# A change to a kernel

A Trainium2 kernel in raw Bass. Each change is traced through the code before it is run; then its result is given, and at the end why.

## The inputs

The reference program's inputs, by name, type and shape:

~~~text
x: float32 [4, 256, 256]
itok_BxS_13_99985: int32 [4, 256]
ctx_2048: float32 [4, 256, 256]
L0_ffn_gate_cp: float32 [2033]
L0_ffn_up_cp: float32 [2033]
L0_ffn_down_cp: float32 [2033]
L1_xattn_Wq: float32 [256, 256]
L1_xattn_bq: float32 [256]
L1_xattn_Wkv: float32 [256, 512]
L1_xattn_bkv: float32 [512]
L1_xattn_Wp: float32 [256, 256]
L1_xattn_bp: float32 [256]
L1_ffn_sw1: float32 [128, 256]
L1_ffn_swg: float32 [128, 256]
L1_ffn_sw2: float32 [256, 128]
L1_ffn_rw1: float32 [16, 128, 64]
L1_ffn_rwg: float32 [16, 128, 64]
L1_ffn_rw2: float32 [16, 64, 128]
L1_ffn_Wg: float32 [16, 256]
L1_ffn_Wdown: float32 [64, 256]
L1_ffn_Wup: float32 [256, 64]
L1_ffn_biases: float32 [16]
~~~

## The kernel

This version passes the check below. Parts that the changes do not touch are left out, as marked.

~~~python
import math
from contextlib import ExitStack
import numpy as np
import concourse.bass as bass
from concourse import mybir
FP32, FP32R, BF16 = mybir.dt.float32, mybir.dt.float32r, mybir.dt.bfloat16
I32, U16, U8 = mybir.dt.int32, mybir.dt.uint16, mybir.dt.uint8
ACT, ALU, AX = mybir.ActivationFunctionType, mybir.AluOpType, mybir.AxisListType
P = 128
T, D = 1024, 256
NT, NK = T // P, D // P
HALF = 512
NE0 = 4
VOCAB = 12500
INTER = 1024
NC = INTER // P
NCP = int(INTER * D / 128.9)
HEADS, HD = 16, 16
NE, LAT, HID, TOPK = 16, 64, 128, 8
RSCALE = 2.5
EPS = 1e-5
MAGIC = 12582912.0
RING = 4
def spline_tables():
# ... lines 25 to 29 left out
    first = 127 * (i // 64) + 2 * (i % 64)
# ... lines 31 to 40 left out
    u16 = np.tile(u, (4, 1)).astype(np.float32)
    high = round_12(u16)
    low = round_12((np.tile(u, (4, 1)) - high).astype(np.float32))
    stacked = np.zeros((P, P), np.float32)
    stacked[0:16], stacked[16:32], stacked[32:48], stacked[48:64] = high, low, high, low
    upper = (seg - (first[:, None, None] - 1 + np.arange(2)[None, :, None])).transpose(2, 1, 0)
    assert upper.min() == 0 and upper.max() == 1
    table = np.tile(a.reshape(16, 4, INTER), (4, 1, 1)).astype(np.float32)
    return table, stacked, upper.astype(np.int32)
def round_12(x):
    b = x.view(np.uint32).astype(np.uint64)
    b = (b + 0x7FF + ((b >> 12) & 1)) & 0xFFFFF000
    return b.astype(np.uint32).view(np.float32)
class Chain:
    def __init__(self, eng, sem):
        self.eng, self.sem, self.n, self.loop = eng, sem, 0, 0
    def mark(self, ins):
        ins.then_inc(self.sem, 1)
        self.n += 1
    def wait(self):
        self.eng.wait_ge(self.sem, self.loop + self.n)
    def link(self, ins):
        self.mark(ins)
        self.wait()
def schedule():
    order = [("norm", 0, n) for n in range(4)]
    order += [("z", j) for j in range(3)] + [("spline", 0)]
    for j in range(16):
        if j + 3 < 16:
            order.append(("z", j + 3))
        order.append(("y", j))
        if 1 + j < 12:
            order.append(("spline", 1 + j))
    order += [("key", n) for n in range(4)] + [("value", n) for n in range(4)]
# ... lines 75 to 86 left out
BANKS = {"spline": 2, "gu": 2, "y": 0}
ORDER = schedule()
# ... lines 89 to 94 left out
KV = range(FIRST[("key", 0)], FIRST[("key", 0)] + 8)
ATTENTION = ORDER.index(("query", 3)) + 1
def drained(n):
    return n + 1 if n < KV[0] else n + 1 - len(KV)
def build(nc, x, ident, ctx_t, tok, cpw, table, stacked, upper, wq, bq, wkv, bkv, bv_t, wp, bp,
          sw1_t, swg_t, sw2_t, rw1_t, rwg_t, rw2_t, wg_t, wdown_t, wup_t, biases, out):
    x_v = x.rearrange("(t p) d -> p t d", p=P)
    out_v = out.rearrange("(t p) d -> p t d", p=P)
    wrow = nc.dram_tensor("router_rows", (NE, T), FP32, kind="Internal").ap()
    es = ExitStack()
    with es:
        limit = nc.sbuf_usable_end
        at = {"": (nc.sbuf_base + 63) // 64 * 64}
        def place(region, name, shape, dt):
            size = int(np.prod(shape[1:])) * {FP32: 4, FP32R: 4, I32: 4, BF16: 2, U16: 2, U8: 1}[dt]
            offset = at[region]
            at[region] = offset + (size + 63) // 64 * 64
            assert at[region] <= limit, (name, at[region], limit)
            return nc.alloc_sbuf_tensor_at(name, shape, dt, offset=offset)
        def sem(name):
            return es.enter_context(nc.semaphore(name))
        X = place("", "X", [P, NT, D], FP32)
# ... lines 117 to 121 left out
        NH = 3
# ... lines 123 to 175 left out
        xk = [place("B", f"xk{n}", [P, NT, P], BF16) for n in range(2)]
        qT = [place("B", f"qT{n}", [P, T], BF16) for n in range(2)]
        kT = [place("B", f"kT{n}", [P, T], BF16) for n in range(2)]
        pu = [place("B", f"pu{n}", [P, T], U16) for n in range(4)]
        pT = [place("B", f"pT{n}", [P, T], BF16) for n in range(4)]
        smax = [place("B", f"smax{n}", [P, 2], FP32) for n in range(4)]
        qsh = [place("B", f"qsh{n}", [P, NT], FP32) for n in range(2)]
        nqsh = [place("B", f"nqsh{n}", [P, NT], FP32) for n in range(2)]
        zsum = [place("B", f"zsum{n}", [P, NT], FP32) for n in range(2)]
        rz = [place("B", f"rz{n}", [P, NT], FP32) for n in range(2)]
        O = place("B", "O", [P, NT, D], FP32)
# ... lines 187 to 223 left out
        top8 = place("D", "top8", [P, NT, TOPK], FP32)
        psum8 = place("D", "psum8", [P, NT], FP32)
        wT = place("D", "wT", [NE, T], FP32)
        wb = [place("D", f"wb{n}", [P, T], FP32) for n in range(2)]
        sq = [place("D", f"sq{n}", [P, 2, HALF], FP32) for n in range(2)]
        hp = [place("D", f"hp{n}", [P, 2, HALF], FP32) for n in range(2)]
        eh = [place("D", f"eh{n}", [P, 2, HALF], FP32R) for n in range(2)]
        el = [place("D", f"el{n}", [P, 2, HALF], FP32R) for n in range(2)]
        (ah, sh_h), (al, sh_l), res = (hh[:, 0, :], hh[:, 1, :]), (hl[:, 0, :], hl[:, 1, :]), xn
        assert at["D"] <= at["B"], (at["D"], at["B"])
        psum = es.enter_context(nc.psum_tensor("psum", [P, 8, HALF], FP32))
        bank = [psum[:, n, :] for n in range(8)]
        scores = [psum[:, 2 * n:2 * n + 2, :].rearrange("p b k -> p (b k)") for n in range(2)]
        turned = [bank[4 + n].bitcast(BF16) for n in range(2)]
        mixed = [bank[6 + n][:, 0:P] for n in range(2)]
        S = {n: sem(n) for n in (
            "x_in", "ident_in", "identb", "ctx_in", "tok_in", "cp_in", "tab_in", "side_in", "wkv_in", "wq_in", "moe_in",
            "e1_in", "wrow_out", "wb_in0", "wb_in1", "stage_in", "stage_out", "out_done",
            "zeroed", "filled", "drained", "vec_own", "act_own", "summed", "residual",
            "variance", "std_ready", "norm_ready", "norm_high", "ctx_high", "ctx_low", "mask_ready",
            "activated", "masked", "high_ready", "low_ready",
            "control", "control_high", "control_low", "piece_raw", "piece_high", "piece_low",
            "kv_plain", "k_biased", "k_scales", "k_steps", "k_ready", "v_round", "wkv_high", "wkv_low",
            "wq_high", "wq_low", "bp_added", "q_ready", "built", "prepped", "qT_ready", "kT_ready",
            "scored", "maxed", "exped", "turn_done", "evac_v", "evac_a", "mix_done", "head_out",
            "o_high", "moe_high", "moe_low", "e1_low", "latent_high", "latent_low",
            "probs", "weights", "squared", "scaled", "expert_high", "expert_low", "expert_sum",
            "acc_high", "acc_low", "res_ready")}
        block = es.enter_context(nc.Block())
        def half(ap, n):
            return ap[:, n * HALF:(n + 1) * HALF]
        def plain(ap):
            return ap.bitcast(FP32) if ap.dtype == FP32R else ap
        def piece(k, high):
            m, c, h = k // 4, k // 2 % 2, k % 2
            raw = wraw[k % 2][:, :]
            if m < 2:
                return half((w3h if high else w3l)[m][:, c, :], h), raw
            return (dnh if high else dnl)[:, c::2, h * P:(h + 1) * P], raw.rearrange("p (x q) -> p q x", q=4)
        tile_slot = [[(1 + 9 * n + t + (t > 5)) % 2 for t in range(NT)] for n in range(2)]
        prep_slot = [0, 1]
        assert (1 + 6) % 2 == prep_slot[1] and (1 + 9 + 6) % 2 == prep_slot[0]
        PAIR_STEPS = 2 * (NT + 2)
        LOG255 = math.log(255.0)
        MOE_LOADS = 16 * 12
        @block.sync
        def _(sp):
            def load(dst, src, name):
                sp.dma_start(dst, src).then_inc(S[name], 16)
            def row(v, n):
                return v.rearrange("(a d) -> a d", a=1).broadcast_to((P, n))
            for n in range(2):
                load(X[:, 4 * n:4 * n + 4, :], x_v[:, 4 * n:4 * n + 4, :], "x_in")
            load(craw[:, :, :], ctx_t.rearrange("(k p) t -> p k t", p=P), "ctx_in")
# ... lines 278 to 309 left out
            def spread(e, n, first):
                if not first:
                    sp.wait_ge(S["scaled"], 2 * (e - 1))
                sp.dma_start(wb[n][:, :], wrow[bass.ds(e, 1), :].broadcast_to((P, T))).then_inc(S[f"wb_in{n}"], 16)
            spread(0, 0, True)
            spread(1, 1, True)
# ... lines 316 to 323 left out
        def _(pool):
# ... lines 325 to 331 left out
            def control(k):
                m, c, h = k // 4, k // 2 % 2, k % 2
                if k == 0:
                    pool.wait_ge(S["tab_in"], 32)
                if k % 4 == 0:
                    pool.wait_ge(S["cp_in"], 16 * (m + 1))
                for s in range(2):
                    n = 2 * k + s
                    if n >= 2:
                        pool.wait_ge(S["control_low"], n - 1)
                    pool.tensor_tensor(df[n % 2][:, :], half(tab[:, 2 * s + c, :], h),
                                       half(cps[:, c + s, :], h), ALU.mult).then_inc(S["control"], 1)
# ... lines 344 to 378 left out
            pool.memset(kparts[:, :, :, D:], 0.0).then_inc(S["zeroed"], 1)
            pool.memset(qs[:, :, HEADS:], 0.0).then_inc(S["zeroed"], 1)
            pool.memset(nqs[:, :, HEADS:], 0.0).then_inc(S["zeroed"], 1)
            pool.wait_ge(S["zeroed"], 13)
            pool.wait_ge(S["k_ready"], 3)
            pool.wait_ge(S["q_ready"], 4)
            def head(h, n, first):
                if not first:
                    pool.wait_ge(S["prepped"], h - 1)
                    pool.wait_ge(S["exped"], 8 * (h - 1))
                pool.tensor_copy(xq[n][:, :, 0:3 * HD].rearrange("p t (r d) -> p t r d", r=3),
                                 qint[:, :, bass.ds(h * HD, HD)].unsqueeze(2)
                                 .broadcast_to((P, NT, 3, HD))).then_inc(S["built"], 1)
                pool.tensor_copy(xk[n][:, :, 0:3 * HD].rearrange("p t (r d) -> p t r d", r=3),
                                 kparts[:, :, :, bass.ds(h * HD, HD)]).then_inc(S["built"], 1)
                pool.tensor_copy(qsh[n][:, :].unsqueeze(2), qs[:, :, bass.ds(h, 1)]).then_inc(S["built"], 1)
                pool.tensor_copy(nqsh[n][:, :].unsqueeze(2), nqs[:, :, bass.ds(h, 1)]).then_inc(S["built"], 1)
            head(0, 0, True)
            head(1, 1, True)
# ... lines 398 to 401 left out
            def low(dst_ap, raw, high, n, name):
                pool.wait_ge(S["moe_high"], n)
                pool.tensor_tensor(dst_ap, raw, plain(high), ALU.subtract).then_inc(S[name], 1)
# ... lines 405 to 423 left out
            def stage_in(e, n, first):
                if not first:
                    pool.wait_ge(S["filled"], MOE0 + 4 * (e - 1))
                pool.tensor_copy(e1s[n][:, :, :], plain(e1[:, bass.ds(e, 1), :, :].rearrange("p o a b -> p (o a) b")))\
                    .then_inc(S["stage_in"], 1)
            def stage_out(e, n, first):
                if not first:
                    pool.wait_ge(S["expert_sum"], e - 1)
                pool.tensor_copy(e2s[n][:, :, :], plain(e2[:, bass.ds(e, 1), :, :].rearrange("p o a b -> p (o a) b")))\
                    .then_inc(S["stage_out"], 1)
            def scale(e, i, n):
                pool.wait_ge(S[f"wb_in{n}"], 16 * (i + 1))
                for h in range(2):
                    pool.wait_ge(S["drained"], drained(MOE0) + 4 * e + 2 * h + 1)
                    pool.tensor_tensor(hp[n][:, h, :], hp[n][:, h, :], half(wb[n][:, :], h),
                                       ALU.mult).then_inc(S["scaled"], 1)
# ... lines 440 to 459 left out
        def _(act):
            def copy(o, i, name, **k):
                act.activation(o, i, ACT.Copy, **k).then_inc(S[name], 1)
            act.wait_ge(S["ctx_in"], 16)
# ... lines 464 to 466 left out
            def controls(k):
                for n in (2 * k, 2 * k + 1):
                    act.wait_ge(S["control"], n + 1)
                    if n >= 4:
                        act.wait_ge(S["filled"], FIRST[("spline", k - 2)] + 2)
                    copy(dst[n % 4][0:64, :], df[n % 2][:, :], "control_high")
            def product_done(j):
                return drained(FIRST[("z", j)] if j < 16 else FIRST[("gu", j)] + 1)
            def highs(j):
                act.wait_ge(S["drained"], product_done(j))
                if j >= NH:
                    act.wait_ge(S["low_ready"], j - NH + 1)
                    act.wait_ge(S["summed"], j - NH + 1)
                copy(ph[j % NH][:, :], prod[j % NH][:, :], "high_ready")
            def root(layer):
                act.wait_ge(S["variance"], layer + 1)
                if layer == 0:
                    act.wait_ge(S["zeroed"], 1)
                act.activation(std[:, :], mv[:, :, 1], ACT.Sqrt, bias=eps[:, :]).then_inc(S["std_ready"], 1)
            def gates(j, n, func):
                act.wait_ge(S["filled"], n + 1)
                if j >= NH:
                    act.wait_ge(S["drained"], product_done(j - NH))
                act.activation(gate_s[j % NH][:, :], bank[n % RING], func).then_inc(S["activated"], 1)
            def norm_highs(entry):
                n, q = FIRST[entry], entry[2]
                act.wait_ge(S["filled"], n + 1)
                copy(half(hh[:, q % 2, :], q // 2), bank[n % RING], "norm_high")
            root(0)
            controls(0)
            for entry in ORDER[:ATTENTION]:
                kind, n = entry[0], FIRST[entry]
                if kind == "norm":
                    layer, q = entry[1:]
                    if q == 0 and layer:
                        root(layer)
                        if layer == 2:
                            act.wait_ge(S["wq_in"], 32)
                            copy(wqh[:, :, :], wqraw[:, :, :], "wq_high")
                    norm_highs(entry)
                elif kind in ("z", "gu"):
                    j = entry[1]
                    gates(j, n, ACT.Silu)
                    if 0 < j < 16:
                        highs(j - 1)
                    if j >= 15:
                        highs(j)
                elif kind == "spline":
                    k = entry[1]
                    act.wait_ge(S["filled"], n + 1)
                    if k >= 2:
                        act.wait_ge(S["piece_low"], k - 1)
                    copy(wraw[k % 2][:, :], bank[n % RING], "piece_raw")
                    if k + 1 < 12:
                        controls(k + 1)
                    act.wait_ge(S["drained"], drained(n + 1))
                    if k == 8:
                        act.wait_ge(S["ctx_low"], 1)
                        act.wait_ge(S["wkv_low"], 1)
                        act.wait_ge(S["mask_ready"], 3)
                    copy(*piece(k, True), "piece_high")
                    if k == 2:
                        act.wait_ge(S["wkv_in"], 48)
                        copy(wkvh[:, :, :], wkvraw[:, :, :], "wkv_high")
                elif kind in ("key", "value"):
                    q = entry[1]
                    act.wait_ge(S["filled"], n + 1)
                    if kind == "key":
                        if q == 0:
                            act.wait_ge(S["control_low"], 24)
                            act.wait_ge(S["filled"], FIRST[("spline", 11)] + 2)
                        copy(kraw[:, 2 * q:2 * q + 2, :].rearrange("p t d -> p (t d)"), bank[n % RING], "kv_plain")
                    else:
                        act.activation(half(vt[:, q // 2, :], q % 2), bank[n % RING], ACT.Identity,
                                       bias=bv[:, q // 2:q // 2 + 1]).then_inc(S["kv_plain"], 1)
            act.wait_ge(S["moe_in"], MOE_LOADS)
            copy(wph[:, :, :], wpraw[:, :, :], "moe_high")
            copy(swh[:, :, :, :].rearrange("p k m n -> p (k m n)"), swraw[:, :, :, :].rearrange("p k m n -> p (k m n)"),
                 "moe_high")
            copy(s2h[:, :], s2raw[:, :], "moe_high")
            copy(wgh[:, :, :], wgraw[:, :, :], "moe_high")
            copy(wdh[:, :, :], wdraw[:, :, :], "moe_high")
            copy(wuh[:, :], wuraw[:, :], "moe_high")
            copy(e2[:, :, 0, :], e2raw[:, :, :], "moe_high")
            def key_turn(h, n):
                act.wait_ge(S["prepped"], h + 1)
                copy(kT[n][:, :], bank[2 * prep_slot[n] + 1].bitcast(BF16), "kT_ready")
            def head_scalar(h, n, first, g0):
                for t in range(NT):
                    g = g0 + t
                    if not (first and n == 0 and t < 4):
                        act.wait_ge(S["turn_done"], g - 3)
                    if t == 0 and not first:
                        act.wait_ge(S["head_out"], h - 1)
                    act.wait_ge(S["maxed"], g + 1)
                    act.activation(pu[t % 4][:, :], scores[tile_slot[n][t]], ACT.Exp, bias=smax[t % 4][:, 1:2],
                                   scale=qsh[n][:, t:t + 1], accum_out=zsum[n][:, t:t + 1]).then_inc(S["exped"], 1)
                    if t == 5:
                        key_turn(h + 1, 1 - n)
                    if t % 2 == 0 and not (first and n == 0 and t == 0):
                        evac_scalar(g - 1, (t - 1) % 8, first and n == 0 and t < 5)
            def evac_scalar(g, t, fresh):
                act.wait_ge(S["turn_done"], g + 1)
                if not fresh:
                    act.wait_ge(S["mix_done"], g - 3)
                copy(pT[t % 4][:, :], turned[t % 2].bitcast(U16), "evac_a")
            act.wait_ge(S["prepped"], 1)
            copy(kT[0][:, :], bank[1].bitcast(BF16), "kT_ready")
            head_scalar(0, 0, True, 0)
            act.wait_ge(S["e1_in"], 64)
            for g in range(4):
                copy(e1[:, 4 * g:4 * g + 4, :, :].rearrange("p e m n -> p (e m n)"),
                     e1raw[:, 4 * g:4 * g + 4, :, :].rearrange("p e m n -> p (e m n)"), "moe_high")
            head_scalar(1, 1, True, 8)
            with act.Fori(1, HEADS // 2) as i:
                head_scalar(2 * i, 0, False, 16 * i)
                head_scalar(2 * i + 1, 1, False, 16 * i + 8)
            evac_scalar(8 * HEADS - 1, 7, False)
            for q in range(4):
                n = FIRST[("oturn", q)]
                act.wait_ge(S["filled"], n + 1)
                copy(half(hh[:, q % 2, :], q // 2), bank[n % RING], "o_high", scale=sv[:, q % 2:q % 2 + 1])
            root(3)
            for q in range(4):
                norm_highs(("norm", 3, q))
            act.wait_ge(S["built"], 4 * (HEADS + 1))
            for q in range(2):
                n = FIRST[("latent", q)]
                act.wait_ge(S["filled"], n + 1)
                copy(half(xlh[:, :], q), bank[n % RING], "latent_high")
            n = FIRST[("router", 0)]
            act.wait_ge(S["filled"], n + 1)
# ... lines 599 to 606 left out
            for q in range(2):
                act.wait_ge(S["drained"], drained(FIRST[("gu", 32 + q)] + 1))
                copy(half(sh_h, q), prod[(32 + q) % NH][:, :], "high_ready")
            def rectify(e, n, first):
                for h in range(2):
                    act.wait_ge(S["filled"], MOE0 + 4 * e + 2 * h + 1)
                    if not first:
                        act.wait_ge(S["drained"], drained(MOE0) + 4 * (e - 2) + 2 * h + 1)
                    act.activation(sq[n][:, h, :], bank[(MOE0 + 2 * h) % RING], ACT.Relu).then_inc(S["act_own"], 1)
                    act.wait_ge(S["act_own"], 2 * e + h + 1)
                    act.activation(sq[n][:, h, :], sq[n][:, h, :], ACT.Square).then_inc(S["squared"], 1)
            def expert_highs(e, n, first):
                for h in range(2):
                    act.wait_ge(S["scaled"], 2 * e + h + 1)
                    if not first:
                        act.wait_ge(S["expert_low"], 2 * (e - 2) + h + 1)
                        act.wait_ge(S["expert_sum"], e - 1)
                    copy(eh[n][:, h, :], hp[n][:, h, :], "expert_high")
            rectify(0, 0, True)
            rectify(1, 1, True)
# ... lines 627 to 641 left out
        def _(dve):
            own = Chain(dve, S["vec_own"])
            def sub(o, a, b, name, k=1):
                dve.tensor_tensor(o, plain(a), plain(b), ALU.subtract).then_inc(S[name], k)
            def norm(layer):
                if layer == 0:
                    dve.wait_ge(S["x_in"], 32)
                for t in range(NT):
                    own.mark(dve.bn_stats(stats[:, t, :], X[:, t, :]))
                own.wait()
                for t in range(NT):
                    ins = dve.bn_aggr(mv[:, t, :], stats[:, t, :])
# ... lines 654 to 659 left out
            def norm_lows(entry):
                n, (layer, q) = FIRST[entry], entry[1:]
                dve.wait_ge(S["norm_high"], 4 * layer + q + 1)
                sub(half(hl[:, q % 2, :], q // 2), bank[n % RING], half(hh[:, q % 2, :], q // 2), "drained")
# ... lines 664 to 677 left out
            def lows(j):
                dve.wait_ge(S["high_ready"], j + 1)
                if j >= NH:
                    dve.wait_ge(S["summed"], j - NH + 1)
                sub(pl[j % NH][:, :], prod[j % NH][:, :], ph[j % NH][:, :], "low_ready")
            def add_sums(layer):
                dve.wait_ge(S["summed"], 16 * (layer + 1))
                for b in range(4):
                    o = X[:, 2 * b:2 * b + 2, :].rearrange("p t d -> p (t d)")
                    ins = dve.tensor_tensor(o, o, bank[4 + b], ALU.add)
                    own.mark(ins) if b < 3 else ins.then_inc(S["residual"], 1)
                own.wait()
                dve.wait_ge(S["residual"], layer + 1)
            def masks():
                dve.wait_ge(S["tok_in"], 16)
                per = VOCAB // NE0
                for e in range(1, NE0):
                    own.mark(dve.tensor_scalar(mask[e][:, :], toki[:, :], float(per * e), None, ALU.is_ge))
                own.wait()
                dve.tensor_scalar(mask[0][:, :], mask[1][:, :], -1.0, 1.0, ALU.mult, ALU.add).then_inc(S["mask_ready"], 1)
                dve.wait_ge(S["mask_ready"], 1)
                for e in range(1, NE0 - 1):
                    sub(mask[e][:, :], mask[e][:, :], mask[e + 1][:, :], "mask_ready")
                    dve.wait_ge(S["mask_ready"], 1 + e)
            def control_lows(k):
                for n in (2 * k, 2 * k + 1):
                    dve.wait_ge(S["control_high"], n + 1)
                    d = dst[n % 4][32:64, :]
                    sub(d, df[n % 2][32:64, :], d, "control_low")
# ... lines 707 to 735 left out
            for entry in ORDER[:ATTENTION]:
# ... lines 737 to 749 left out
                elif kind == "z":
# ... lines 751 to 754 left out
                    if j == 15:
                        lows(j)
                elif kind == "gu":
                    j = entry[1]
                    product(j, n, n + 1)
                    lows(j)
                    next(kv, None)
                elif kind == "spline":
                    k = entry[1]
                    if k == 0:
# ... lines 765 to 775 left out
                    if k == 2:
                        dve.wait_ge(S["wkv_high"], 1)
                        sub(wkvl[:, :, :], wkvraw[:, :, :], wkvh[:, :, :], "wkv_low")
                elif kind == "vturn":
                    k = entry[1]
                    if k == 0:
# ... lines 782 to 784 left out
                    dve.tensor_copy(vint[:, :, k * P:(k + 1) * P],
                                    bank[n % RING].bitcast(BF16).rearrange("p (t d) -> p t d", t=NT))\
                       .then_inc(S["drained"], 1)
                elif kind == "query":
                    q = entry[1]
                    t2 = slice(2 * q, 2 * q + 2)
                    qf = qraw[:, t2, :].rearrange("p t d -> p (t d)")
                    qg = qraw[:, t2, :].rearrange("p t (h d) -> p (t h) d", d=HD)
                    if q == 0:
                        dve.wait_ge(S["wq_in"], 32)
# ... lines 795 to 798 left out
                    dve.wait_ge(S["drained"], drained(n))
                    own.link(dve.tensor_reduce(qmax[:, t2, :], qg.rearrange("p (t h) d -> p t h d", t=2),
                                               AX.X, ALU.max, apply_absolute_value=True))
                    own.link(dve.tensor_scalar(qs[:, t2, 0:HEADS], qmax[:, t2, :], 0.25 / 127.0, 1e-8, ALU.mult, ALU.max))
                    own.mark(dve.tensor_scalar(nqs[:, t2, 0:HEADS], qs[:, t2, 0:HEADS], -1.0, None, ALU.mult))
                    own.link(dve.reciprocal(qrs[:, t2, :], qs[:, t2, 0:HEADS]))
                    own.link(dve.tensor_scalar(qrs[:, t2, :], qrs[:, t2, :], 0.25, None, ALU.mult))
                    own.link(dve.tensor_tensor(qg, qg, qrs[:, t2, :].rearrange("p t h -> p (t h)").unsqueeze(2)
                                               .broadcast_to((P, 2 * HEADS, HD)), ALU.mult))
                    dve.tensor_scalar(qint[:, t2, 0:D], qraw[:, t2, :], MAGIC, -MAGIC,
                                      ALU.add, ALU.add).then_inc(S["q_ready"], 1)
            def evac_vector(g, t, fresh):
                dve.wait_ge(S["turn_done"], g + 1)
                if not fresh:
                    dve.wait_ge(S["mix_done"], g - 3)
                dve.tensor_copy(pT[t % 4][:, :], turned[t % 2].bitcast(U16)).then_inc(S["evac_v"], 1)
            def head_output(h, n):
                dve.wait_ge(S["mix_done"], 8 * h + 8)
                own.link(dve.reciprocal(rz[n][:, :], zsum[n][:, :]))
                own.link(dve.tensor_scalar(rz[n][:, :], rz[n][:, :], 1e-8, None, ALU.max))
                dve.tensor_tensor(O[:, :, bass.ds(h * HD, HD)], mixed[n].rearrange("p (t d) -> p t d", t=NT),
                                  rz[n][:, :].unsqueeze(2).broadcast_to((P, NT, HD)), ALU.mult).then_inc(S["head_out"], 1)
            def head_vector(h, n, first, g0):
                dve.wait_ge(S["built"], 4 * h + 4)
                for t in range(NT):
                    g = g0 + t
                    dve.wait_ge(S["scored"], g + 1)
                    if not (first and n == 0 and t < 4):
                        dve.wait_ge(S["exped"], g - 3)
                    own.link(dve.reduce_max(smax[t % 4][:, 0:1], scores[tile_slot[n][t]], AX.X))
                    dve.tensor_scalar(smax[t % 4][:, 1:2], smax[t % 4][:, 0:1], nqsh[n][:, t:t + 1], LOG255,
                                      ALU.mult, ALU.add).then_inc(S["maxed"], 1)
                    if t == 5:
                        dve.wait_ge(S["prepped"], h + 2)
                        dve.tensor_copy(qT[1 - n][:, :], bank[2 * prep_slot[1 - n]].bitcast(BF16)).then_inc(S["qT_ready"], 1)
                    if t % 2 == 0 and not (first and n == 0 and t == 0):
                        evac_vector(g - 2, (t - 2) % 8, first and n == 0 and t < 6)
                    if t == 4 and not (first and n == 0):
                        head_output(h - 1, 1 - n)
            dve.wait_ge(S["prepped"], 1)
            dve.tensor_copy(qT[0][:, :], bank[0].bitcast(BF16)).then_inc(S["qT_ready"], 1)
            head_vector(0, 0, True, 0)
            head_vector(1, 1, True, 8)
            before = own.n
            with dve.Fori(1, HEADS // 2) as i:
                own.loop = (i - 1) * PAIR_STEPS
                head_vector(2 * i, 0, False, 16 * i)
                head_vector(2 * i + 1, 1, False, 16 * i + 8)
            assert own.n - before == PAIR_STEPS
            own.n, own.loop = before + (HEADS // 2 - 1) * PAIR_STEPS, 0
            evac_vector(8 * HEADS - 2, 6, False)
            head_output(HEADS - 1, 1)
            for q in range(4):
                n = FIRST[("oturn", q)]
# ... lines 853 to 869 left out
            dve.wait_ge(S["probs"], 1)
            own.link(dve.tensor_tensor(pick[:, :, :], prob[:, :, :], biasb[:, :].unsqueeze(1).broadcast_to((P, NT, NE)), ALU.add))
            for t in range(NT):
                own.mark(dve.max(top8[:, t, :], pick[:, t, :]))
            own.wait()
            for t in range(NT):
                own.mark(dve.match_replace(left[:, t, :], top8[:, t, :], pick[:, t, :], -3.0e38))
            own.wait()
            own.link(dve.tensor_tensor(pick[:, :, :], pick[:, :, :], left[:, :, :], ALU.not_equal))
            own.link(dve.tensor_tensor(prob[:, :, :], prob[:, :, :], pick[:, :, :], ALU.mult))
            own.link(dve.reduce_sum(psum8[:, :], prob[:, :, :], AX.X))
            own.link(dve.reciprocal(psum8[:, :], psum8[:, :]))
            own.link(dve.tensor_scalar(psum8[:, :], psum8[:, :], RSCALE, None, ALU.mult))
            dve.tensor_tensor(prob[:, :, :], prob[:, :, :], psum8[:, :].unsqueeze(2).broadcast_to((P, NT, NE)),
                              ALU.mult).then_inc(S["drained"], 1)
# ... lines 885 to 895 left out
            def hidden(e, n, first):
                for h in range(2):
                    dve.wait_ge(S["squared"], 2 + 2 * e + h + 1)
                    dve.wait_ge(S["filled"], MOE0 + 4 * e + 2 * h + 2)
                    if not first:
                        dve.wait_ge(S["expert_high"], 2 * (e - 2) + h + 1)
                        dve.wait_ge(S["expert_low"], 2 * (e - 2) + h + 1)
                    dve.tensor_tensor(hp[n][:, h, :], sq[n][:, h, :], bank[(MOE0 + 2 * h + 1) % RING],
                                      ALU.mult).then_inc(S["drained"], 2)
            def expert_lows(e, n, first):
                for h in range(2):
                    dve.wait_ge(S["expert_high"], 2 * e + h + 1)
                    if not first:
                        dve.wait_ge(S["expert_sum"], e - 1)
                    sub(el[n][:, h, :], hp[n][:, h, :], eh[n][:, h, :], "expert_low")
# ... lines 911 to 932 left out
        def _(pe):
            def free(n, count=1):
                for b in range(n, n + count):
                    if b >= RING:
                        last = b - RING
                        if last in KV:
                            pe.wait_ge(S["kv_plain"], last - KV[0] + 1)
                        else:
                            pe.wait_ge(S["drained"], drained(last))
            def mm3(o, lhs, rhs, start, stop, group=True):
                pe.matmul(o, lhs[0], rhs[0], start=start, stop=False, skip_group_check=not group)
                pe.matmul(o, lhs[0], rhs[1], start=False, stop=False, skip_group_check=not group)
                return pe.matmul(o, lhs[1], rhs[0], start=False, stop=stop, skip_group_check=not group)
            def both(h, l, *ix):
                return h[ix], l[ix]
            ALL = slice(None)
            def cols(a, n=P):
                return slice(a, a + n)
            def normal(k, h):
                return both(hh, hl, ALL, k, cols(h * HALF, HALF))
            def norm_turns(entry, src):
                n, q = FIRST[entry], entry[-1]
                free(n)
                k, h = q % 2, q // 2
                for t in range(4):
                    mm = pe.transpose(bank[n % RING][:, t * P:(t + 1) * P], src[:, 4 * h + t, k * P:(k + 1) * P], idf[:, :])
                mm.then_inc(S["filled"], 1)
            def projected(n, o_lhs, o_rhs, extra=None):
                free(n)
                for t in range(2):
                    o = bank[n % RING][:, t * D:(t + 1) * D]
                    for k in range(NK):
                        mm = mm3(o, o_lhs(k, t), o_rhs(k), k == 0, k == NK - 1)
                mm.then_inc(S["filled"], 1)
            def sums(j, lhs, rhs, first, last):
                pe.wait_ge(S["low_ready"], j + 1)
                pe.wait_ge(S["high_ready"], j + 1)
                for t in range(4):
                    tile = 4 * (j % 2) + t
                    o = bank[4 + tile // 2][:, (tile % 2) * D:(tile % 2 + 1) * D]
                    mm = mm3(o, lhs(t), rhs, first and tile % 2 == 0, last, group=False)
                mm.then_inc(S["summed"], 1)
            def hidden_parts(j):
                return lambda t: both(ph[j % NH], pl[j % NH], ALL, cols(t * P))
            pe.wait_ge(S["ident_in"], 16)
            for entry in ORDER[:ATTENTION]:
# ... lines 979 to 994 left out
                elif kind == "y":
# ... lines 996 to 999 left out
                    else:
# ... lines 1001 to 1003 left out
                        sums(j, hidden_parts(j), both(dnh, dnl, ALL, (j - 16) // 2), j < 18, j >= 30)
                elif kind == "gu":
                    j = entry[1]
                    c, h = (j - 16) // 2, j % 2
# ... lines 1008 to 1012 left out
                    for m in range(2):
                        for k in range(NK):
                            mm = mm3(bank[(n + m) % RING], both(w3h[m], w3l[m], ALL, k, cols(c * P)), normal(k, h), k == 0, k == 1)
                        mm.then_inc(S["filled"], 1)
                elif kind == "spline":
                    k = entry[1]
                    if k == 0:
# ... lines 1020 to 1022 left out
                    for s in range(2):
                        pe.wait_ge(S["control_low"], 2 * k + s + 1)
                        pe.matmul(bank[(n + s) % RING], u_r[:, :], dst[(2 * k + s) % 4][:, :],
                                  start=True, stop=True).then_inc(S["filled"], 1)
                elif kind == "key":
                    q = entry[1]
                    if q == 0:
                        pe.wait_ge(S["wkv_low"], 1)
                    projected(n, lambda k, t: both(ch, cl, ALL, k, cols((2 * q + t) * P)),
                              lambda k: both(wkvh, wkvl, ALL, k, cols(0, D)))
                elif kind == "value":
                    q = entry[1]
                    free(n)
                    for k in range(NK):
                        mm = mm3(bank[n % RING], both(wkvh, wkvl, ALL, k, cols(D + q // 2 * P)),
                                 both(ch, cl, ALL, k, cols(q % 2 * HALF, HALF)), k == 0, k == 1)
                    mm.then_inc(S["filled"], 1)
                elif kind == "vturn":
                    k = entry[1]
                    free(n)
# ... lines 1043 to 1047 left out
                    mm.then_inc(S["filled"], 1)
                elif kind == "query":
                    q = entry[1]
                    if q == 0:
                        pe.wait_ge(S["wq_low"], 1)
                    if q % 2 == 0:
                        pe.wait_ge(S["drained"], drained(FIRST[("norm", 2, q + 1)]))
                    projected(n, lambda k, t: both(hh, hl, ALL, k, cols((2 * q + t) * P)),
                              lambda k: both(wqh, wql, ALL, k))
            def prepare(h, n):
                pe.wait_ge(S["built"], 4 * h + 2)
                for src, b in ((xq[n], 0), (xk[n], 1)):
                    o = bank[2 * prep_slot[n] + b].bitcast(BF16)
                    for t in range(NT):
                        mm = pe.transpose(o[:, t * P:(t + 1) * P], src[:, t, :], idb[:, :])
                mm.then_inc(S["prepped"], 1)
            def turn(g, t, fresh, done):
                if not fresh:
                    pe.wait_ge(S["evac_a"] if t % 2 else S["evac_v"], done)
                pe.wait_ge(S["exped"], g + 1)
                for c in range(NT):
                    mm = pe.transpose(turned[t % 2][:, c * P:(c + 1) * P],
                                      pu[t % 4][:, c * P:(c + 1) * P].bitcast(BF16), idb[:, :])
                mm.then_inc(S["turn_done"], 1)
            def mix(t, h, n, done):
                pe.wait_ge(S["evac_a"] if t % 2 else S["evac_v"], done)
                for c in range(NT):
                    mm = pe.matmul(mixed[n][:, t * HD:(t + 1) * HD], pT[t % 4][:, c * P:(c + 1) * P],
                                   vint[:, c, bass.ds(h * HD, HD)], start=c == 0, stop=c == NT - 1)
                mm.then_inc(S["mix_done"], 1)
            def head_tensor(h, n, first, g0, e0):
                pe.wait_ge(S["qT_ready"], h + 1)
                pe.wait_ge(S["kT_ready"], h + 1)
                begin = first and n == 0
                for t in range(NT):
                    g = g0 + t
                    if t == 6:
                        pe.wait_ge(S["exped"], g)
                    elif t != 7 and not (begin and t < 2):
                        pe.wait_ge(S["exped"], g - 1)
                    if t == 7:
                        pe.wait_ge(S["qT_ready"], h + 2)
                        pe.wait_ge(S["kT_ready"], h + 2)
                    for b in range(2):
                        mm = pe.matmul(scores[tile_slot[n][t]][:, b * HALF:(b + 1) * HALF],
                                       qT[n][:, t * P:(t + 1) * P], kT[n][:, b * HALF:(b + 1) * HALF],
                                       start=True, stop=True)
                    mm.then_inc(S["scored"], 1)
                    if t == 5:
                        pe.wait_ge(S["exped"], g)
                        prepare(h + 1, 1 - n)
                    if not (begin and t < 2):
                        turn(g - 2, (t - 2) % 8, begin and t < 4, e0 + (t - 2) // 2)
                    if not (begin and t < 3):
                        back = t < 3
                        if t == 3 and not first:
                            pe.wait_ge(S["head_out"], h - 1)
                        mix((t - 3) % 8, h - 1 if back else h, 1 - n if back else n, e0 + (t - 3) // 2 + 1)
            pe.wait_ge(S["drained"], drained(FIRST[("query", 3)]))
            prepare(0, 0)
            head_tensor(0, 0, True, 0, 0)
            head_tensor(1, 1, True, 8, 4)
            with pe.Fori(1, HEADS // 2) as i:
                head_tensor(2 * i, 0, False, 16 * i, 8 * i)
                head_tensor(2 * i + 1, 1, False, 16 * i + 8, 8 * i + 4)
            last = 8 * HEADS
            mix(5, HEADS - 1, 1, last // 2 - 1)
            turn(last - 2, 6, False, last // 2 - 1)
            mix(6, HEADS - 1, 1, last // 2)
            turn(last - 1, 7, False, last // 2 - 1)
            mix(7, HEADS - 1, 1, last // 2)
            pe.wait_ge(S["head_out"], HEADS)
            for q in range(4):
                norm_turns(("oturn", q), O)
            pe.wait_ge(S["moe_low"], 7)
            for q in range(4):
                n = FIRST[("proj", q)]
                if q % 2 == 0:
                    pe.wait_ge(S["drained"], drained(FIRST[("oturn", q + 1)]))
                projected(n, lambda k, t: both(hh, hl, ALL, k, cols((2 * q + t) * P)), lambda k: both(wph, wpl, ALL, k))
            for q in range(4):
                pe.wait_ge(S["norm_ready"], 24 + 4 * (q // 2 + 1))
                norm_turns(("norm", 3, q), xn)
# ... lines 1131 to 1158 left out
            def expert(e, n):
                pe.wait_ge(S["stage_in"], e + 1)
                for h in range(2):
                    for m in range(2):
                        pe.wait_ge(S["drained"], drained(MOE0) + 4 * e + 2 * h + m - RING)
                        o = bank[(MOE0 + 2 * h + m) % RING]
                        pe.matmul(o, e1s[n][:, m, :], half(xlh[:, :], h), start=True, stop=False)
                        pe.matmul(o, e1s[n][:, m, :], half(xll[:, :], h), start=False, stop=True).then_inc(S["filled"], 1)
            def expert_sums(e, n, first, last):
                pe.wait_ge(S["stage_out"], e + 1)
                for h in range(2):
                    pe.wait_ge(S["expert_low"], 2 * e + h + 1)
                    o = bank[4 + h]
                    pe.matmul(o, e2s[n][:, :, :].rearrange("p a b -> p (a b)"), eh[n][:, h, :], start=first, stop=False, skip_group_check=True)
                    mm = pe.matmul(o, e2s[n][:, :, :].rearrange("p a b -> p (a b)"), el[n][:, h, :], start=False, stop=last, skip_group_check=True)
                mm.then_inc(S["expert_sum"], 1)
            expert(0, 0)
# ... lines 1176 to 1197 left out
def kernel(**inputs):
# ... lines 1199 to 1201 left out
    turned = lambda v: np.ascontiguousarray(np.swapaxes(v, -1, -2))
# ... lines 1203 to 1224 left out
    args = {n: nc.dram_tensor(f"in_{n}", v.shape, mybir.dt.from_np(v.dtype), kind="ExternalInput").ap()
            for n, v in arrays.items()}
    out = nc.dram_tensor("out", (T, D), FP32, kind="ExternalOutput").ap()
# ... lines 1228 to 1231 left out
~~~

## The check

Each version is built for the chip and then run in the instruction-level simulator with its race detector on. The run must end, and the outputs must be finite and agree with the reference within bounds. A version can fail by a data race, a semaphore race, a deadlock, NaN or inf, wrong values, a read of memory that it has not written, or a refusal by the build. The simulator fills memory that was never written with NaN and refuses most reads of bytes that still belong to an earlier tile. The race detector takes semaphore waits and drains, with what follows from them, as order. Queue order serves between TensorE's matmuls and transposes, except in the row-tile case below; on another engine it does not order a compute instruction's write after an earlier compute instruction's read, whatever the distance. It also counts as data races, when nothing orders them, two engines on one PSUM bank and 32-partition quadrant, reads included; two matmuls from different row tiles of one tiling mode into one bank and quadrant; and two Pool instructions in which different Q7 cores both read or both write the same 16 partitions, the cores being counted from each operand's start partition. A wait on an engine's compute instruction covers its earlier compute instructions. Most reads of SBUF or PSUM bytes last written under another tensor's name are refused, padding included.

## Change 1, to the kernel above

~~~diff
--- before.py
+++ after.py
@@ -59,6 +59,8 @@
         self.n += 1
     def wait(self):
         self.eng.wait_ge(self.sem, self.loop + self.n)
+    def wait_for(self, n):
+        self.eng.wait_ge(self.sem, self.loop + n)
     def link(self, ins):
         self.mark(ins)
         self.wait()
@@ -233,9 +235,9 @@
         assert at["D"] <= at["B"], (at["D"], at["B"])
         psum = es.enter_context(nc.psum_tensor("psum", [P, 8, HALF], FP32))
         bank = [psum[:, n, :] for n in range(8)]
-        scores = [psum[:, 2 * n:2 * n + 2, :].rearrange("p b k -> p (b k)") for n in range(2)]
-        turned = [bank[4 + n].bitcast(BF16) for n in range(2)]
-        mixed = [bank[6 + n][:, 0:P] for n in range(2)]
+        scores = [psum[:, 2 * n:2 * n + 2, :].rearrange("p b k -> p (b k)") for n in range(3)]
+        turned = bank[6].bitcast(BF16)
+        mixed = bank[7][:, 0:P]
         S = {n: sem(n) for n in (
             "x_in", "ident_in", "identb", "ctx_in", "tok_in", "cp_in", "tab_in", "side_in", "wkv_in", "wq_in", "moe_in",
             "e1_in", "wrow_out", "wb_in0", "wb_in1", "stage_in", "stage_out", "out_done",
@@ -260,9 +262,9 @@
             if m < 2:
                 return half((w3h if high else w3l)[m][:, c, :], h), raw
             return (dnh if high else dnl)[:, c::2, h * P:(h + 1) * P], raw.rearrange("p (x q) -> p q x", q=4)
-        tile_slot = [[(1 + 9 * n + t + (t > 5)) % 2 for t in range(NT)] for n in range(2)]
-        prep_slot = [0, 1]
-        assert (1 + 6) % 2 == prep_slot[1] and (1 + 9 + 6) % 2 == prep_slot[0]
+        tile_slot = [(1 + t + (t > 5)) % 3 for t in range(NT)]
+        prep_slot = (1 + 6) % 3
+        assert (NT + 1) % 3 == 0
         PAIR_STEPS = 2 * (NT + 2)
         LOG255 = math.log(255.0)
         MOE_LOADS = 16 * 12
@@ -550,7 +552,7 @@
             copy(e2[:, :, 0, :], e2raw[:, :, :], "moe_high")
             def key_turn(h, n):
                 act.wait_ge(S["prepped"], h + 1)
-                copy(kT[n][:, :], bank[2 * prep_slot[n] + 1].bitcast(BF16), "kT_ready")
+                copy(kT[n][:, :], bank[2 * prep_slot + 1].bitcast(BF16), "kT_ready")
             def head_scalar(h, n, first, g0):
                 for t in range(NT):
                     g = g0 + t
@@ -559,7 +561,7 @@
                     if t == 0 and not first:
                         act.wait_ge(S["head_out"], h - 1)
                     act.wait_ge(S["maxed"], g + 1)
-                    act.activation(pu[t % 4][:, :], scores[tile_slot[n][t]], ACT.Exp, bias=smax[t % 4][:, 1:2],
+                    act.activation(pu[t % 4][:, :], scores[tile_slot[t]], ACT.Exp, bias=smax[t % 4][:, 1:2],
                                    scale=qsh[n][:, t:t + 1], accum_out=zsum[n][:, t:t + 1]).then_inc(S["exped"], 1)
                     if t == 5:
                         key_turn(h + 1, 1 - n)
@@ -569,9 +571,9 @@
                 act.wait_ge(S["turn_done"], g + 1)
                 if not fresh:
                     act.wait_ge(S["mix_done"], g - 3)
-                copy(pT[t % 4][:, :], turned[t % 2].bitcast(U16), "evac_a")
+                copy(pT[t % 4][:, :], turned.bitcast(U16), "evac_a")
             act.wait_ge(S["prepped"], 1)
-            copy(kT[0][:, :], bank[1].bitcast(BF16), "kT_ready")
+            copy(kT[0][:, :], bank[2 * prep_slot + 1].bitcast(BF16), "kT_ready")
             head_scalar(0, 0, True, 0)
             act.wait_ge(S["e1_in"], 64)
             for g in range(4):
@@ -811,12 +813,12 @@
                 dve.wait_ge(S["turn_done"], g + 1)
                 if not fresh:
                     dve.wait_ge(S["mix_done"], g - 3)
-                dve.tensor_copy(pT[t % 4][:, :], turned[t % 2].bitcast(U16)).then_inc(S["evac_v"], 1)
+                dve.tensor_copy(pT[t % 4][:, :], turned.bitcast(U16)).then_inc(S["evac_v"], 1)
             def head_output(h, n):
                 dve.wait_ge(S["mix_done"], 8 * h + 8)
                 own.link(dve.reciprocal(rz[n][:, :], zsum[n][:, :]))
                 own.link(dve.tensor_scalar(rz[n][:, :], rz[n][:, :], 1e-8, None, ALU.max))
-                dve.tensor_tensor(O[:, :, bass.ds(h * HD, HD)], mixed[n].rearrange("p (t d) -> p t d", t=NT),
+                dve.tensor_tensor(O[:, :, bass.ds(h * HD, HD)], mixed.rearrange("p (t d) -> p t d", t=NT),
                                   rz[n][:, :].unsqueeze(2).broadcast_to((P, NT, HD)), ALU.mult).then_inc(S["head_out"], 1)
             def head_vector(h, n, first, g0):
                 dve.wait_ge(S["built"], 4 * h + 4)
@@ -825,18 +827,20 @@
                     dve.wait_ge(S["scored"], g + 1)
                     if not (first and n == 0 and t < 4):
                         dve.wait_ge(S["exped"], g - 3)
-                    own.link(dve.reduce_max(smax[t % 4][:, 0:1], scores[tile_slot[n][t]], AX.X))
+                    own.mark(dve.reduce_max(smax[t % 4][:, 0:1], scores[tile_slot[t]], AX.X))
+                    if t % 2 == 0 and not (first and n == 0 and t == 0):
+                        evac_vector(g - 2, (t - 2) % 8, first and n == 0 and t < 6)
+                    read = own.n
+                    if t == 3 and not (first and n == 0):
+                        head_output(h - 1, 1 - n)
+                    own.wait_for(read)
                     dve.tensor_scalar(smax[t % 4][:, 1:2], smax[t % 4][:, 0:1], nqsh[n][:, t:t + 1], LOG255,
                                       ALU.mult, ALU.add).then_inc(S["maxed"], 1)
                     if t == 5:
                         dve.wait_ge(S["prepped"], h + 2)
-                        dve.tensor_copy(qT[1 - n][:, :], bank[2 * prep_slot[1 - n]].bitcast(BF16)).then_inc(S["qT_ready"], 1)
-                    if t % 2 == 0 and not (first and n == 0 and t == 0):
-                        evac_vector(g - 2, (t - 2) % 8, first and n == 0 and t < 6)
-                    if t == 4 and not (first and n == 0):
-                        head_output(h - 1, 1 - n)
+                        dve.tensor_copy(qT[1 - n][:, :], bank[2 * prep_slot].bitcast(BF16)).then_inc(S["qT_ready"], 1)
             dve.wait_ge(S["prepped"], 1)
-            dve.tensor_copy(qT[0][:, :], bank[0].bitcast(BF16)).then_inc(S["qT_ready"], 1)
+            dve.tensor_copy(qT[0][:, :], bank[2 * prep_slot].bitcast(BF16)).then_inc(S["qT_ready"], 1)
             head_vector(0, 0, True, 0)
             head_vector(1, 1, True, 8)
             before = own.n
@@ -1057,22 +1061,22 @@
             def prepare(h, n):
                 pe.wait_ge(S["built"], 4 * h + 2)
                 for src, b in ((xq[n], 0), (xk[n], 1)):
-                    o = bank[2 * prep_slot[n] + b].bitcast(BF16)
+                    o = bank[2 * prep_slot + b].bitcast(BF16)
                     for t in range(NT):
                         mm = pe.transpose(o[:, t * P:(t + 1) * P], src[:, t, :], idb[:, :])
                 mm.then_inc(S["prepped"], 1)
             def turn(g, t, fresh, done):
                 if not fresh:
-                    pe.wait_ge(S["evac_a"] if t % 2 else S["evac_v"], done)
+                    pe.wait_ge(S["evac_v"] if t % 2 else S["evac_a"], done)
                 pe.wait_ge(S["exped"], g + 1)
                 for c in range(NT):
-                    mm = pe.transpose(turned[t % 2][:, c * P:(c + 1) * P],
+                    mm = pe.transpose(turned[:, c * P:(c + 1) * P],
                                       pu[t % 4][:, c * P:(c + 1) * P].bitcast(BF16), idb[:, :])
                 mm.then_inc(S["turn_done"], 1)
-            def mix(t, h, n, done):
+            def mix(t, h, done):
                 pe.wait_ge(S["evac_a"] if t % 2 else S["evac_v"], done)
                 for c in range(NT):
-                    mm = pe.matmul(mixed[n][:, t * HD:(t + 1) * HD], pT[t % 4][:, c * P:(c + 1) * P],
+                    mm = pe.matmul(mixed[:, t * HD:(t + 1) * HD], pT[t % 4][:, c * P:(c + 1) * P],
                                    vint[:, c, bass.ds(h * HD, HD)], start=c == 0, stop=c == NT - 1)
                 mm.then_inc(S["mix_done"], 1)
             def head_tensor(h, n, first, g0, e0):
@@ -1081,28 +1085,23 @@
                 begin = first and n == 0
                 for t in range(NT):
                     g = g0 + t
-                    if t == 6:
-                        pe.wait_ge(S["exped"], g)
-                    elif t != 7 and not (begin and t < 2):
-                        pe.wait_ge(S["exped"], g - 1)
-                    if t == 7:
-                        pe.wait_ge(S["qT_ready"], h + 2)
-                        pe.wait_ge(S["kT_ready"], h + 2)
+                    if t and not (begin and t < 3):
+                        pe.wait_ge(S["exped"], g - 1 if t > 5 else g - 2)
                     for b in range(2):
-                        mm = pe.matmul(scores[tile_slot[n][t]][:, b * HALF:(b + 1) * HALF],
+                        mm = pe.matmul(scores[tile_slot[t]][:, b * HALF:(b + 1) * HALF],
                                        qT[n][:, t * P:(t + 1) * P], kT[n][:, b * HALF:(b + 1) * HALF],
                                        start=True, stop=True)
                     mm.then_inc(S["scored"], 1)
                     if t == 5:
-                        pe.wait_ge(S["exped"], g)
+                        pe.wait_ge(S["exped"], g - 1)
                         prepare(h + 1, 1 - n)
                     if not (begin and t < 2):
-                        turn(g - 2, (t - 2) % 8, begin and t < 4, e0 + (t - 2) // 2)
+                        turn(g - 2, (t - 2) % 8, begin and t == 2, e0 + (t - 1) // 2)
                     if not (begin and t < 3):
                         back = t < 3
-                        if t == 3 and not first:
-                            pe.wait_ge(S["head_out"], h - 1)
-                        mix((t - 3) % 8, h - 1 if back else h, 1 - n if back else n, e0 + (t - 3) // 2 + 1)
+                        if t == 3 and not begin:
+                            pe.wait_ge(S["head_out"], h)
+                        mix((t - 3) % 8, h - 1 if back else h, e0 + (t - 3) // 2 + 1)
             pe.wait_ge(S["drained"], drained(FIRST[("query", 3)]))
             prepare(0, 0)
             head_tensor(0, 0, True, 0, 0)
@@ -1111,11 +1110,11 @@
                 head_tensor(2 * i, 0, False, 16 * i, 8 * i)
                 head_tensor(2 * i + 1, 1, False, 16 * i + 8, 8 * i + 4)
             last = 8 * HEADS
-            mix(5, HEADS - 1, 1, last // 2 - 1)
+            mix(5, HEADS - 1, last // 2 - 1)
             turn(last - 2, 6, False, last // 2 - 1)
-            mix(6, HEADS - 1, 1, last // 2)
-            turn(last - 1, 7, False, last // 2 - 1)
-            mix(7, HEADS - 1, 1, last // 2)
+            mix(6, HEADS - 1, last // 2)
+            turn(last - 1, 7, False, last // 2)
+            mix(7, HEADS - 1, last // 2)
             pe.wait_ge(S["head_out"], HEADS)
             for q in range(4):
                 norm_turns(("oturn", q), O)
~~~

### Trace

1. The hunks in order.
- `Chain.wait_for(n)` is new: it waits on `vec_own` at `loop + n`.
- `scores` becomes three pairs of banks (0-1, 2-3, 4-5). `turned` is bank 6 alone, and `mixed` is 128 columns of bank 7.
- `tile_slot` is one list modulo 3. `prep_slot` is a single number, with a new assert.
- ACT: `key_turn`, the exp, `evac_scalar` and the first kT copy take the new banks.
- DVE: `reduce_max` is marked only; `evac_vector` and `head_output` (now at t == 3) come before the `tensor_scalar`; the qT copy reads the new bank.
- PE `prepare`, `turn` and `mix`: new banks, and `turn` swaps which evacuation semaphore it awaits.
- PE `head_tensor`: new `exped` waits, no t == 7 waits, `head_out` at `h`, new `done` values. The tail follows.

2. Slots by hand. `(1 + t + (t > 5)) % 3` gives t0..t7 = 1,2,0,1,2,0,2,0. `prep_slot` = 7 % 3 = 1, falling between t5 and t6. The sequence is 1,2,0,1,2,0,P1,2,0, nine positions, so each head starts again at 1, and `(NT + 1) % 3 == 0` holds. The highest bank used is 5, so there is no overlap with 6 or 7.

3. Does each score write follow the last read of its slot? `exped` at k means that tiles 0..k-1 are done.
- t1 follows the previous head's t6, which is tile g-3; `exped >= g-2` covers it.
- t2 follows t7, again g-3. t3, t4 and t5 follow t0, t1 and t2, also g-3.
- t6 follows t4, tile g-2, and the wait is `g - 1`. t7 follows t5, also g-2, with `g - 1`.
- The `reduce_max` of a tile precedes its `maxed`, and so its exp.
All tiles with t > 0 are ordered.

4. Slot 1 around `prepare`. Its previous user is t3. At t == 5, `exped >= g - 1` means that tile g-2 = t3 is done. The next user is the following head's t0, which sits behind `qT_ready >= h + 1` and `kT_ready >= h + 1`. DVE reads bank 2 and ACT reads bank 3, so those two do not share a bank. The removed t == 7 waits guarded a slot that t7 no longer takes.

5. First head. `prepare(0, 0)` now writes banks 2,3 behind `drained(FIRST[("query", 3)])`; t1 takes 4,5 and t2 takes 0,1 with no `exped` wait. Earlier readers of 0-3 are the query drains on DVE and ACT's norm copies, which `norm_lows` awaited before its `drained`. Banks 4-7 were read by `add_sums`, which DVE did earlier in its queue. The query lines are partly left out, but the printed `drained(n)` wait before the `tensor_reduce` agrees. At t3, `exped >= 1` covers t0.

6. One bank for `turned`: is the previous tile evacuated before each transpose? Even tiles leave by DVE (`evac_v`), odd ones by ACT (`evac_a`). An odd tile G needs `evac_v >= (G+1)/2`; an even G needs `evac_a >= G/2`. The call passes `e0 + (t - 1) // 2` for G = g0+t-2.
- t=3, head 0: G=1, `evac_v >= 1`, right.
- t=4: G=2, `evac_a >= 1`, right.
- Head 2 (g0=16, e0=8), t=0: G=14, value 8-1=7, right; t=1: G=15, value 8, right.
- Tail: G=126 needs `evac_a >= 63`, passed 63; G=127 needs `evac_v >= 64`, passed 64.
Only G=0 is fresh. Since turn G waits for evacuation G-1, ACT and DVE never read bank 6 together.

7. One bank for `mixed`. Head h's first mix, at t == 3, waits `head_out >= h`, so the output of head h-1 has read bank 7. `head_output(h-1)` waits `mix_done >= 8h`, whose last mix is at PE step t=2 of head h. Head 0 skips the wait and nothing precedes it there. Head 1 waits for 1, which DVE gives at its t=3. Each group of 16 columns starts and ends before the next group, so clearing the bank's written bits loses no open sum.

8. DVE's new order: is `smax` column 0 ready for the `tensor_scalar`? `read = own.n` is taken after the `reduce_max` mark, and `evac_vector` does not touch `own`. `own.wait_for(read)` therefore names exactly that mark. `head_output`'s links raise the same semaphore further, from the same engine, so the wait stays true and no other engine can meet it. Reuse of `smax[t % 4]` is behind `exped >= g - 3`, which covers both the exp and the older `tensor_scalar` through `maxed`.

9. The count in the loop. Per head there are 8 marks and 2 links, ten; two heads give 20 = `2 * (NT + 2)`. The assert holds, and `own.loop = (i - 1) * PAIR_STEPS` matches the increments.

10. `rz` and `zsum`. The reciprocal of head h overwrites `rz[n]`, which head h-2's product read on DVE. Queue order would not serve, but `mix_done` for head h follows PE's wait on `head_out >= h`, which covers it. ACT writes `zsum[n]` for head h behind `head_out >= h - 1`, enough for two buffers.

11. Can DVE's earlier blocking close a cycle? At even t it waits for turn(g-2) before giving `maxed` for g. That turn needs exp g-2, and `evac_a` of g-3, which ACT issues at step t-2 right after exp g-2. PE's score g needs at most exp g-2. None needs `maxed` for g.
- t=3: DVE waits for the previous head's last mix, issued at PE step 2. It needs ACT's evacuation of t7, done at ACT step 0 after exp t0. That evacuation needs PE step 1's turn, which needs DVE's step 0 evacuation. None needs exp t3.
- PE step 3 issues turn(t1) before its `head_out` wait, so ACT step 2's evacuation of t1 is free to go.
- t=4: ACT waits for turn(t3), behind `prepare` at PE step 5. `prepare` needs exp t3 and `built`; Pool's build of head h+1 needs only `exped >= 8h`.
- t=5: DVE gives `maxed` first and then waits for `prepped`.
- t=6: turn(t4) needs exp t4 and `evac_a` of t3, both past.
No cycle appears.

12. Tail. `prepare(16, 0)` leaves banks 2,3 read by the last qT and kT copies, and no wait at t == 7 remains. Do the `oturn` transposes race with them? `head_out >= HEADS` follows the qT copy on DVE, and `mix(7, HEADS - 1, last // 2)` waits for `evac_a` 64, which ACT issues after the kT copy. A wait on a later compute instruction covers the earlier compute instructions of that engine. Banks 0,1 and 4,5 are covered by `exped >= 128` in the last turn.

13. Operands. `turned.bitcast(U16)` is 1024 two-byte elements in one 2 KiB bank, read only by DVE and ACT. The Trainium skill's page "PSUM — Partial Sum Buffer" allows such reads at element alignment. PE still writes PSUM alone, each matmul within one bank. No SBUF is added.

14. Weighing: no fault was found. The riskiest new access is the transpose into the single bank 6, closed by `pe.wait_ge(S["evac_v"] if t % 2 else S["evac_a"], done)` with the counts of step 6. Next is the shared bank 7, closed by `pe.wait_ge(S["head_out"], h)`. The forecast is a pass; the remaining doubt lies in the left-out query drains and a longer dependency ring.

Verdict before the run: it passes the check (chance of passing: 93 in 100).

### Result

The version passed the check.

## Why change 1 passed

A near version failed with a data race:

~~~text
PsumBankConflict: PSUM bank conflict (core 0): DVE READ(psum) and the earlier PE WRITE(psum) both use PSUM bank 7, partitions 0-31, and nothing orders them: the earlier instruction is PE instruction #1133 and engine DVE is only synchronized with PE instructions through #1098.
Prior Instruction I-4088 :  PE Matmult wait:S[evac_v]>=6 out=[dt.float32@psum_set+3744:[[4096, 128], [1, 16]]] in=[dt.bfloat16@vint_73_set+16:[[2048, 128], [1, 16]], dt.bfloat16@pT2_133_set:[[1024, 128], [1, 128]]] start_tensor_calc=True stop_tensor_calc=False tile_size=(128, 128) tile_position=(0, 0) 
[cut]
~~~

From that version to this one (the hunks that bear on the fault; 4 others are left out):

~~~diff
--- before.py
+++ after.py
@@ -236,5 +238,5 @@
         scores = [psum[:, 2 * n:2 * n + 2, :].rearrange("p b k -> p (b k)") for n in range(3)]
         turned = bank[6].bitcast(BF16)
-        mixed = [bank[7][:, n * P:(n + 1) * P] for n in range(2)]
+        mixed = bank[7][:, 0:P]
         S = {n: sem(n) for n in (
             "x_in", "ident_in", "identb", "ctx_in", "tok_in", "cp_in", "tab_in", "side_in", "wkv_in", "wq_in", "moe_in",
@@ -829,5 +831,8 @@
                     if t % 2 == 0 and not (first and n == 0 and t == 0):
                         evac_vector(g - 2, (t - 2) % 8, first and n == 0 and t < 6)
-                    own.wait()
+                    read = own.n
+                    if t == 3 and not (first and n == 0):
+                        head_output(h - 1, 1 - n)
+                    own.wait_for(read)
                     dve.tensor_scalar(smax[t % 4][:, 1:2], smax[t % 4][:, 0:1], nqsh[n][:, t:t + 1], LOG255,
                                       ALU.mult, ALU.add).then_inc(S["maxed"], 1)
@@ -835,6 +840,4 @@
                         dve.wait_ge(S["prepped"], h + 2)
                         dve.tensor_copy(qT[1 - n][:, :], bank[2 * prep_slot].bitcast(BF16)).then_inc(S["qT_ready"], 1)
-                    if t == 4 and not (first and n == 0):
-                        head_output(h - 1, 1 - n)
             dve.wait_ge(S["prepped"], 1)
             dve.tensor_copy(qT[0][:, :], bank[2 * prep_slot].bitcast(BF16)).then_inc(S["qT_ready"], 1)
@@ -1097,7 +1100,7 @@
                     if not (begin and t < 3):
                         back = t < 3
-                        if t == 3 and not first:
-                            pe.wait_ge(S["head_out"], h - 1)
-                        mix((t - 3) % 8, h - 1 if back else h, 1 - n if back else n, e0 + (t - 3) // 2 + 1)
+                        if t == 3 and not begin:
+                            pe.wait_ge(S["head_out"], h)
+                        mix((t - 3) % 8, h - 1 if back else h, e0 + (t - 3) // 2 + 1)
             pe.wait_ge(S["drained"], drained(FIRST[("query", 3)]))
             prepare(0, 0)
~~~

The weak place is bank 7, which takes the mixes of every head. The near version gave each head parity its own 128 columns of that bank. `head_output(h - 1, 1 - n)` waited only for `mix_done >= 8h`, while PE went on mixing head h. Its wait, `head_out >= h - 1`, protected only the same half, two heads back.

The message shows this. Offset 3744 is 3584 + 128 + 32, so bank 7, n = 1, tile 2. `evac_v >= 6` is `4 + (5 - 3) // 2 + 1`, head 1 at step 5. The DVE read is likely the product in `head_output(0, 0)`. Different columns do not help: the PSUM page of the Trainium skill counts a collision by bank and quadrant.

Now `if t == 3 and not begin: pe.wait_ge(S["head_out"], h)` holds head h's first mix until the previous output has been read, and `mix_done` orders the other direction. That order is also why one 128-column area suffices.

The move of `head_output` to t == 3 matters too. At t == 4, with the new PE wait, DVE would first wait for `scored` of t4, which PE issues in step 4, behind the wait in step 3: a cycle (not run). The kernel before the change kept the two parities in banks 6 and 7.

On a chip. No chip run of this version is shown, and a pass in the simulator leaves that open.

The trace in hindsight. The forecast was right. Step 7 decided it: the `head_out >= h` wait against `mix_done >= 8h`; step 11 showed that DVE can give that signal in time. One false phrase, step 11: "needs only `exped >= 8h`". Pool's `head(h + 1)` also waits `prepped >= h`; `prepare(h)`, a head earlier, already exceeds that, so no cycle follows. Step 11 also passes over the `mix_done` waits of the evacuations; DVE's at t = 6 needs head h's tile 0 mixed, which its own t = 3 output has released. The counts in steps 2, 6, 9 and 12 recompute. Step 5 rested partly on left-out query lines; the pass settles that doubt and the one about a longer ring for the simulator.

To carry over. When double-buffered PSUM outputs are folded into one bank and quadrant, order every write of the next group against the read of the previous one, even at other columns (here after it), and then check that the reading engine can reach that read without waiting for anything queued behind the new wait.
